# A change to a kernel

A Trainium2 kernel in Tile. Each change is traced through the code before it is run; then its result is given, and at the end why.

## The inputs

From the reference program:

~~~python
kernel_name = 'mk_seq_preln_d1_jaxref_r8_28c167'
~~~

The reference program's inputs, by name, type and shape:

~~~text
L0_attn_hidden_states: float32 [4, 1024, 256]
L0_attn_in_proj_w: float32 [768, 256]
L0_attn_dt_proj_w: float32 [256, 128]
L0_attn_dt_proj_b: float32 [256]
L0_attn_A_log: float32 [256, 32]
L0_attn_D_param: float32 [256]
L0_attn_out_proj_w: float32 [256, 256]
L0_attn_gate_w: float32 [704, 256]
L0_attn_up_w: float32 [704, 256]
L0_attn_down_w: float32 [256, 704]
L0_attn_norm1_w: float32 [256]
L0_attn_norm2_w: float32 [256]
L0_ffn_W1: float32 [1024, 256]
L0_ffn_W2: float32 [256, 1024]
L0_ffn_W3: float32 [1024, 256]
~~~

## The kernel

This version passes the check below.

~~~python
from collections import defaultdict
from contextlib import ExitStack
from functools import partial
import concourse.bass as bass
import concourse.tile as tile
from concourse import mybir
from concourse._compat import with_exitstack
F32 = mybir.dt.float32
AF = mybir.ActivationFunctionType
ALU = mybir.AluOpType
PSUM = bass.MemoryType.PSUM
DRAM = bass.MemoryType.DRAM
P = 128
BATCH, SEQ, DM = 4, 1024, 256
DFF = 704
HID = 1024
T = 512
TT = T // P
EPS = 1e-5
CZ, CXB, CC, CDT = 0, 256, 384, 640
@with_exitstack
def tile_block(ctx: ExitStack, tc: tile.TileContext, a, out):
    nc = tc.nc
    wp = ctx.enter_context(tc.tile_pool(name="w", bufs=1))
    p1 = ctx.enter_context(tc.tile_pool(name="p1", bufs=1))
    p2 = ctx.enter_context(tc.tile_pool(name="p2", bufs=2))
    p3 = ctx.enter_context(tc.tile_pool(name="p3", bufs=3))
    pda = ctx.enter_context(tc.tile_pool(name="pda", bufs=4))
    pub = ctx.enter_context(tc.tile_pool(name="pub", bufs=6))
    sm = ctx.enter_context(tc.tile_pool(name="sm", bufs=4))
    dr = ctx.enter_context(tc.tile_pool(name="dr", bufs=2, space=DRAM))
    ps_b = ctx.enter_context(tc.tile_pool(name="ps_b", bufs=1, space=PSUM))
    ps_x = ctx.enter_context(tc.tile_pool(name="ps_x", bufs=1, space=PSUM))
    ps_y = ctx.enter_context(tc.tile_pool(name="ps_y", bufs=1, space=PSUM))
    ps_m = ctx.enter_context(tc.tile_pool(name="ps_m", bufs=4, space=PSUM))
    ctx.enter_context(tc.manual_schedule())
    def dense_psum():
        return ps_m.tile([P, T], F32, tag="dense", name="dense")
    def load(name, shape, src, queue=nc.sync):
        t = wp.tile(shape, F32, tag=name, name=name)
        queue.dma_start(out=t, in_=src)
        return t
    def load_x(u):
        u["x"] = p3.tile([P, TT, DM], F32, tag="x", name="x")
        b, c = u["b"], u["c"]
        nc.sync.dma_start(
            out=u["x"], in_=a["x"][b, c * T : (c + 1) * T, :].rearrange("(t p) d -> p t d", p=P)
        )
    us = [{"b": b, "c": c} for b in range(BATCH) for c in range(SEQ // T)]
    load_x(us[0])
    n1 = load("n1", [P, 2], a["n1"])
    ident = load("ident", [P, P], a["ident"])
    win = load("win", [P, 2, 768], a["win"].rearrange("(k p) f -> p k f", p=P))
    dtw = load("dtw", [P, DM], a["dtw"])
    dtb = load("dtb", [P, 2], a["dtb"])
    nega = load("nega", [P, 64], a["alog"])
    esel = p3.tile([P, 4, P], F32, tag="si", name="esel")
    nc.sync.dma_start(out=esel, in_=a["esel"])
    n2 = load("n2", [P, 2], a["n2"])
    dpar = load("dpar", [P, 2], a["dpar"])
    rsel = load("rsel", [P, 8, 32], a["rsel"])
    mhalf = wp.tile([P, TT], F32, tag="mhalf", name="mhalf")
    nc.vector.memset(mhalf, -0.5)
    w2h = wp.tile([P, 8, DM], F32, tag="w2h", name="w2h")
    W = {}
    def load_k(name, cols, queue=nc.sync):
        W[name] = load(name, [P, 2, cols], a[name].rearrange("(k p) f -> p k f", p=P), queue)
    def load_wd():
        wd = W["wd"] = wp.tile([P, 6, DM], F32, tag="wd", name="wd")
        nc.sync.dma_start(
            out=wd[:, 0:5, :], in_=a["wd"][0:640, :].rearrange("(k p) f -> p k f", p=P)
        )
        nc.sync.dma_start(out=wd[0:64, 5, :], in_=a["wd"][640:DFF, :])
    def load_first():
        big = W["big"] = p1.tile([P, 8, T], F32, tag="big", name="w2big")
        nc.scalar.dma_start(out=big[:, :, 0:DM], in_=a["w2"].rearrange("(k p) f -> p k f", p=P))
        load_k("wg", 768, nc.scalar)
        load_k("wu", 640, nc.scalar)
        load_k("wo", DM, nc.scalar)
    def load_had():
        W["had"] = load("had", [P, P], a["had"])
    load_x(us[1])
    def wake_pe():
        p = dense_psum()
        for _ in range(3):
            nc.tensor.matmul(p, lhsT=ident, rhs=us[0]["x"][:, 0:2, :], start=True, stop=True)
    def scale_win(lo, hi):
        for k in range(2):
            w = win[:, k, lo:hi]
            nc.vector.tensor_scalar(w, w, n1[:, k : k + 1], None, ALU.mult)
    def scale_k(name, k):
        w = W[name][:, k, :]
        nc.scalar.activation(w, w, AF.Identity, scale=n2[:, k : k + 1])
    def hadamard(step):
        big = W["big"]
        src, dst = big[:, :, 0:DM], big[:, :, DM:T]
        if step % 2:
            src, dst = dst, src
        h = 1 << step
        for lo in range(8):
            if lo & h:
                continue
            nc.gpsimd.tensor_tensor(dst[:, lo, :], src[:, lo, :], src[:, lo + h, :], ALU.add)
            nc.gpsimd.tensor_tensor(dst[:, lo + h, :], src[:, lo, :], src[:, lo + h, :], ALU.subtract)
    def hadamard_end(k):
        pw = dense_psum().rearrange("p (k d) -> p k d", k=2)
        for j in range(2):
            nc.tensor.matmul(
                pw[:, j, :], lhsT=W["had"], rhs=W["big"][:, k + j, DM:T], start=True, stop=True
            )
        nc.scalar.mul(w2h[:, k : k + 2, :], pw, 1.0 / 32.0)
    def row_stats(u, src, ts, centred=True):
        if 0 in ts:
            u["mv"] = sm.tile([P, 2, TT], F32, tag="mv", name="mv")
        for t in ts:
            junk = p1.tile([P, DM], F32, tag="junk", name="junk")
            nm, ms = u["mv"][:, 0, t : t + 1], u["mv"][:, 1, t : t + 1]
            if centred:
                nc.scalar.activation(
                    junk, src[:, t, :], AF.Identity, scale=-1.0 / (16 * DM), accum_out=nm
                )
            nc.scalar.activation(
                junk,
                src[:, t, :],
                AF.Square,
                bias=nm if centred else 0.0,
                scale=1.0 / 16,
                accum_out=ms,
            )
    def row_stats_first(u, src):
        u["mv"] = sm.tile([P, 2, TT], F32, tag="mv", name="mv")
        st = sm.tile([P, TT, 6], F32, tag="st", name="st")
        ag = sm.tile([P, TT, 2], F32, tag="ag", name="ag")
        for t in range(TT):
            nc.vector.bn_stats(st[:, t, :], src[:, t, :])
        for t in range(TT):
            nc.vector.bn_aggr(ag[:, t, :], st[:, t, :])
        nc.vector.tensor_copy(u["mv"][:, 1, :], ag[:, :, 1])
        nc.vector.tensor_scalar(u["mv"][:, 0, :], ag[:, :, 0], -1.0 / 16, None, ALU.mult)
    def rsqrt_eps(dst, var):
        nc.gpsimd.tensor_scalar(dst, var, EPS, 1.0, ALU.add, ALU.mult)
        nc.gpsimd.tensor_tensor(dst, dst, mhalf, ALU.pow)
    def scaled_rows(dst, src, scale, bias, ts):
        for t in ts:
            nc.scalar.activation(
                dst[:, t, :],
                src[:, t, :],
                AF.Identity,
                bias=bias[:, t : t + 1] if bias is not None else 0.0,
                scale=scale[:, t : t + 1],
            )
    def transposes(u, src):
        u["pt"] = [dense_psum() for _ in range(2)]
        for k in range(2):
            for t in range(TT):
                nc.tensor.transpose(
                    u["pt"][k][:, t * P : (t + 1) * P], src[:, t, k * P : (k + 1) * P], ident
                )
    def transposed(u, name, copies=(nc.scalar.copy, nc.scalar.copy)):
        u[name] = p3.tile([P, 2, T], F32, tag="T", name=name)
        for k in range(2):
            copies[k](u[name][:, k, :], u["pt"][k])
    def project(w, col, n, src, dst=None):
        if dst is None:
            dst = dense_psum()
        for k in range(2):
            nc.tensor.matmul(
                dst[:n],
                lhsT=w[:, k, col : col + n],
                rhs=src[:, k, :],
                start=(k == 0),
                stop=(k == 1),
            )
        return dst
    todo = defaultdict(lambda: defaultdict(list))
    def at(tick, lane, fn, *args):
        todo[tick][lane].append(partial(fn, *args))
    def run(tick, lane):
        for fn in todo[tick].pop(lane, ()):
            fn()
    def gated(tick, u, dst, wa, wb, chunks, src, z=None):
        g = [{} for _ in chunks]
        pe_z, act_z = z[0]["z"] if z else (None, None)
        def pe(i, name, w):
            c, n = chunks[i]
            if n < P:
                both = project(W[w], c * P, 2 * n, u[src])
                g[i]["pg"], g[i]["pu"] = both, both[n:]
            else:
                g[i][name] = project(W[w], c * P, n, u[src])
        def silus():
            for i, (_, n) in enumerate(chunks):
                g[i]["si"] = p3.tile([P, T], F32, tag="si", name="si")
                nc.scalar.activation(g[i]["si"][:n], g[i]["pg"][:n], AF.Silu)
            if z:
                act_z(z[1])
        def up(i):
            n = chunks[i][1]
            g[i]["up"] = p3.tile([P, T], F32, tag="up", name="up")
            nc.scalar.copy(g[i]["up"][:n], g[i]["pu"][:n])
        def product(i):
            c, n = chunks[i]
            nc.gpsimd.tensor_tensor(u[dst][:n, c, :], g[i]["si"][:n], g[i]["up"][:n], ALU.mult)
        three = len(chunks) == 3
        steps = [(i, *s) for s in (("pg", wa), ("pu", wb)) for i in range(len(chunks))]
        steps = [s for s in steps if chunks[s[0]][1] == P or s[1] == "pg"]
        late = z and len(steps) == 6
        steps = [(pe, *s) for s in steps]
        if z:
            steps.insert(3, (pe_z, z[1]))
        for k, step in enumerate(steps):
            at(tick + k // 2, "PE", *step)
        at(tick + 1, "ACTend" if three else "ACT", silus)
        at(tick + 2, "ACT", up, 0)
        for i in range(1, len(chunks)):
            if i == 2 and late:
                at(tick + 3, "ACT", up, i)
            else:
                at(tick + 2, "ACTend", up, i)
        at(tick + 2, "POOL", product, 0)
        for i in range(1, len(chunks)):
            at(tick + 3, "POOL", product, i)
    def add_rows(tick, u, lhs, rhs, per_tick, lane="PE"):
        po = {}
        def pe(t):
            if t % 2 == 0:
                po[t // 2] = dense_psum().rearrange("p (t d) -> p t d", t=2)
            left, right = lhs(), rhs()
            n = len(left)
            for k in range(n):
                nc.tensor.matmul(
                    po[t // 2][:, t % 2, :],
                    lhsT=left[k][:, t * P : (t + 1) * P],
                    rhs=right[k],
                    start=(k == 0),
                    stop=(k == n - 1),
                )
        def add(i):
            hr = u["hr"][:, 2 * i : 2 * i + 2, :]
            nc.vector.tensor_tensor(hr, hr, po[i], ALU.add)
        for t in range(TT):
            at(tick + t // per_tick, lane, pe, t)
            if t % 2:
                at(tick + t // per_tick + 1, "DVE", add, t // 2)
    def pre(u, H):
        s = {}
        def small():
            s["small"] = t = sm.tile([P, 4, TT], F32, tag="s", name="s")
            rr, nmr = t[:, 0, :], t[:, 1, :]
            nc.gpsimd.tensor_scalar(rr, u["mv"][:, 1, :], 1.0 + EPS, EPS * EPS, ALU.mult, ALU.add)
            nc.gpsimd.tensor_tensor(rr, rr, mhalf, ALU.pow)
            nc.gpsimd.tensor_tensor(nmr, u["mv"][:, 0, :], rr, ALU.mult)
            nc.gpsimd.tensor_scalar(nmr, nmr, 16.0, None, ALU.mult)
            s["rr"], s["nmr"] = rr, nmr
        def small_end():
            r1, nm1 = (s["small"][:, i, :] for i in (2, 3))
            rsqrt_eps(r1, u["mv"][:, 1, :])
            nc.gpsimd.tensor_tensor(nm1, u["mv"][:, 0, :], r1, ALU.mult)
            nc.gpsimd.tensor_scalar(nm1, nm1, 16.0, None, ALU.mult)
            u["r1"], u["nm1"] = r1, nm1
        def un(ts):
            if 0 in ts:
                s["un"] = p1.tile([P, TT, DM], F32, tag="tok", name="un")
            scaled_rows(s["un"], u["x"], s["rr"], s["nmr"], ts)
        def un_dve(ts):
            for t in ts:
                nc.vector.tensor_scalar(
                    s["un"][:, t, :],
                    u["x"][:, t, :],
                    s["rr"][:, t : t + 1],
                    s["nmr"][:, t : t + 1],
                    ALU.mult,
                    ALU.add,
                )
        def pe_x():
            s["px"] = project(win, CXB, P, u["ut"])
            s["pr"] = project(win, CDT, P, u["ut"])
        def act_x():
            s["xb"] = p2.tile([P, T], F32, tag="tmp", name="xb")
            nc.scalar.copy(s["xb"], s["px"])
            s["raw"] = p2.tile([P, T], F32, tag="tmp", name="raw")
            nc.scalar.copy(s["raw"], s["pr"])
        def dma_xb():
            u["xbd"] = dr.tile([P, T], F32, tag="xbd", name="xbd")
            nc.sync.dma_start(out=u["xbd"], in_=s["xb"])
        def dma_xr(kv):
            if kv == 0:
                u["xr"] = p2.tile([P, 2, T], F32, tag="xr", name="xr")
            for b in range(4):
                rows = u["xbd"][32 * kv + 8 * b : 32 * kv + 8 * b + 8, :]
                nc.sync.dma_start(
                    out=u["xr"][32 * b : 32 * b + 32, kv, :],
                    in_=rows.unsqueeze(0).broadcast_to([4, 8, T]),
                )
        def pe_dt(hs=(0, 1)):
            if 0 in hs:
                s["pv"] = {}
            for h in hs:
                s["pv"][h] = dense_psum()
                nc.tensor.matmul(
                    s["pv"][h], lhsT=dtw[:, h * P : (h + 1) * P], rhs=s["raw"], start=True, stop=True
                )
        def act_dt(h):
            if h == 0:
                s["dt"] = [p2.tile([P, T], F32, tag="dt", name="dt") for _ in range(2)]
                u["dtd"] = dr.tile([2, 32, 4, T], F32, tag="dtd", name="dtd")
                u["ud"] = dr.tile([2, 32, 4, T], F32, tag="ud", name="ud")
            nc.scalar.activation(s["dt"][h], s["pv"][h], AF.Softplus, bias=dtb[:, h : h + 1])
        def dma_dt(h):
            nc.sync.dma_start(out=u["dtd"][h].rearrange("m b t -> b m t"), in_=s["dt"][h])
        def make_u(h, eng):
            s["du"] = p1.tile([P, T], F32, tag="du", name="du")
            eng.tensor_tensor(s["du"], s["dt"][h], u["xr"][:, h, :], ALU.mult)
        def dma_u(h):
            nc.sync.dma_start(out=u["ud"][h].rearrange("m b t -> b m t"), in_=s["du"])
        def pe_c(h):
            s["pc"] = project(win, CC + h * P, P, u["ut"])
        def act_c(h):
            if h == 0:
                u["cd"] = dr.tile([2, P, T], F32, tag="cd", name="cd")
            s["cc", h] = p2.tile([P, T], F32, tag="tmp", name="cc")
            nc.scalar.copy(s["cc", h], s["pc"])
        def dma_c(h):
            nc.sync.dma_start(out=u["cd"][h], in_=s["cc", h])
        def pe_z(h):
            s["pz", h] = project(win, CZ + h * P, P, u["ut"])
        def act_z(h):
            if h == 0:
                u["zs"] = p2.tile([P, 2, T], F32, tag="zs", name="zs")
            nc.scalar.activation(u["zs"][:, h, :], s["pz", h], AF.Silu)
        u["z"] = pe_z, act_z
        def pe_raw():
            s["pr"] = project(win, CDT, P, u["ut"])
        def act_raw():
            s["raw"] = p2.tile([P, T], F32, tag="tmp", name="raw")
            nc.scalar.copy(s["raw"], s["pr"])
        def pe_xb():
            s["px"] = project(win, CXB, P, u["ut"])
        def act_xb():
            s["xb"] = p2.tile([P, T], F32, tag="tmp", name="xb")
            nc.scalar.copy(s["xb"], s["px"])
        def widen():
            wx = p3.tile([P, T], F32, tag="up", name="wx")
            s["wx"] = wx.rearrange("p (k f) -> p k f", k=2)
            for k in range(2):
                nc.gpsimd.tensor_copy(
                    s["wx"][:, k, 0:P].rearrange("p (b j i) -> p b j i", b=4, j=4),
                    win[:, k, CXB : CXB + 32]
                    .rearrange("p (b i) -> p b i", b=4)
                    .unsqueeze(2)
                    .broadcast_to([P, 4, 4, 8]),
                )
                nc.gpsimd.tensor_copy(
                    s["wx"][:, k, P : 2 * P].rearrange("p (n q) -> p n q", q=4),
                    win[:, k, CXB + 64 : CXB + 96].unsqueeze(2).broadcast_to([P, 32, 4]),
                )
        def pe_xr():
            s["pxr"] = project(s["wx"], 0, P, u["ut"])
        def pe_br():
            u["pb"] = ps_b.tile([P, T], F32, tag="b", name="pb")
            project(s["wx"], P, P, u["ut"], u["pb"])
        def copy_xr():
            u["xr"] = p2.tile([P, 2, T], F32, tag="xr", name="xr")
            nc.vector.tensor_copy(u["xr"][:, 0, :], s["pxr"])
        def copy_br():
            u["br", 0] = p1.tile([P, T], F32, tag="br", name="br")
            nc.vector.tensor_copy(u["br", 0], u["pb"])
        def u_first():
            s["du"] = p1.tile([P, T], F32, tag="du", name="du")
            nc.vector.tensor_tensor(s["du"], s["dt"][0], s["pxr"], ALU.mult)
        def spread_first(b, name, src):
            p = u[name, b] = dense_psum()
            rhs = s["dt"][0] if src == "dt" else s["du"]
            nc.tensor.matmul(p, lhsT=esel[:, b, :], rhs=rhs, start=True, stop=True)
        if H == 0:
            at(-20, "DVE", row_stats_first, u, u["x"])
            at(-18, "ACT", un, (0, 1))
            at(-18, "DVE", un_dve, (2, 3))
            at(-18, "DVE", scale_win, CDT, CDT + P)
            at(-18, "DVE", scale_win, CXB, CXB + P)
            at(-19, "POOL", small)
            at(-18, "POOL", widen)
            at(-18, "POOL", small_end)
            at(-17, "PE", lambda: transposes(u, s["un"]))
            at(-17, "ACTend", transposed, u, "ut", (nc.scalar.copy, nc.vector.tensor_copy))
            at(-16, "PE", pe_raw)
            at(-16, "PE", pe_xr)
            at(-16, "DVE", scale_win, CZ, CXB)
            at(-16, "DVE", scale_win, CC, CDT)
            at(-15, "ACT", act_raw)
            at(-14, "PE", pe_dt, (0,))
            at(-14, "PE", pe_br)
            at(-13, "ACT", act_dt, 0)
            at(-13, "DVE", u_first)
            at(-13, "SP", dma_dt, 0)
            at(-13, "SP", dma_u, 0)
            for b in (0, 1):
                at(-12, "PE", spread_first, b, "pdt", "dt")
                at(-12, "PE", spread_first, b, "pu", "du")
            at(-13, "DVE", copy_xr)
            at(-13, "DVE", copy_br)
            at(-2, "PEend", pe_c, 0)
            at(-2, "ACTend", act_c, 0)
            at(-1, "SP", dma_c, 0)
            at(-2, "PEend", spread_first, 2, "pdt", "dt")
            at(-2, "PEend", spread_first, 3, "pdt", "dt")
            at(-2, "PEend", spread_first, 2, "pu", "du")
            at(-1, "PE", spread_first, 3, "pu", "du")
            at(0, "PE", pe_xb)
            at(0, "PE", pe_dt, (1,))
            at(1, "ACT", act_xb)
            at(1, "ACTend", act_dt, 1)
            at(2, "PE", pe_c, 1)
            at(2, "SP", dma_xb)
            at(3, "PE", pe_z, 0)
            at(3, "ACT", act_c, 1)
            at(4, "PE", pe_z, 1)
            at(4, "ACTend", act_z, 0)
            at(4, "ACTend", act_z, 1)
            at(3, "SPend", dma_dt, 1)
            at(3, "SPend", dma_xr, 1)
            at(5, "SPend", dma_c, 1)
            at(7, "POOL", make_u, 1, nc.gpsimd)
            at(9, "SPend", dma_u, 1)
            return
        if H == 32:
            at(0, "ACTend", lambda: row_stats(u, u["x"], (0, 1)))
            at(1, "ACTend", lambda: row_stats(u, u["x"], (2, 3)))
            at(3, "POOL", small)
            at(5, "POOL", small_end)
            at(4, "ACT", un, (0, 1))
            at(5, "ACT", un, (2, 3))
            at(6, "PE", lambda: transposes(u, s["un"]))
            at(6, "ACTend", transposed, u, "ut")
        else:
            at(H - 54, "SP", load_x, u)
            at(H - 45, "ACTend", lambda: row_stats(u, u["x"], (0, 1)))
            at(H - 43, "ACTend", lambda: row_stats(u, u["x"], (2, 3)))
            at(H - 39, "POOL", small)
            at(H - 37, "POOL", small_end)
            at(H - 32, "ACT", un, (0, 1))
            at(H - 31, "ACT", un, (2, 3))
            at(H - 30, "PE", lambda: transposes(u, s["un"]))
            at(H - 30, "ACTend", transposed, u, "ut")
        at(H - 24, "PE", pe_x)
        at(H - 23, "ACT", act_x)
        at(H - 22, "SP", dma_xb)
        at(H - 19, "SPend", dma_xr, 0)
        at(H - 17, "SPend", dma_xr, 1)
        at(H - 16, "PE", pe_dt)
        at(H - 16, "PE", pe_c, 0)
        if H == 32:
            for h in range(2):
                at(H - 11, "PE", pe_z, h)
                at(H - 11, "ACTend", act_z, h)
        at(H - 15, "ACT", act_dt, 0)
        at(H - 15, "ACT", act_dt, 1)
        at(H - 14, "ACT", act_c, 0)
        at(H - 13, "POOL", make_u, 0, nc.gpsimd)
        at(H - 13, "SPend", dma_dt, 0)
        at(H - 11, "SPend", dma_c, 0)
        at(H - 11, "SPend", dma_u, 0)
        at(H - 10, "PE", pe_c, 1)
        at(H - 9, "ACT", act_c, 1)
        at(H - 1, "SPend", dma_c, 1)
        at(H + 5, "SPend", dma_dt, 1)
        at(H + 5, "POOL", make_u, 1, nc.gpsimd)
        at(H + 7, "SPend", dma_u, 1)
    def post(u, E, other):
        s = {}
        def hr(ts):
            if 0 in ts:
                u["hr"] = p2.tile([P, TT, DM], F32, tag="hr", name="hr")
            scaled_rows(u["hr"], u["x"], u["r1"], u["nm1"], ts)
        def small2():
            t = sm.tile([P, 2, TT], F32, tag="s2", name="s2")
            r3 = t[:, 1, :]
            rsqrt_eps(r3, u["mv"][:, 1, :])
            s["r3"] = r3
        def small3():
            t = sm.tile([P, 2, TT], F32, tag="s2", name="s2")
            nm, r4 = t[:, 0, :], t[:, 1, :]
            nm16, var = u["mv"][:, 0, :], u["mv"][:, 1, :]
            rsqrt_eps(r4, var)
            nc.gpsimd.tensor_tensor(nm, nm16, r4, ALU.mult)
            nc.gpsimd.tensor_scalar(nm, nm, 16.0, None, ALU.mult)
            s["r4"], s["nm"] = r4, nm
        def hn(scale, bias):
            s["tok"] = p1.tile([P, TT, DM], F32, tag="tok", name="hn")
            scaled_rows(s["tok"], u["hr"], s[scale], s[bias] if bias else None, range(TT))
        def big(name):
            u[name] = p1.tile([P, 8, T], F32, tag="big", name=name)
        def store():
            b, c = u["b"], u["c"]
            nc.sync.dma_start(
                out=out[b, c * T : (c + 1) * T, :].rearrange("(t p) d -> p t d", p=P), in_=u["hr"]
            )
        at(E + 3, "ACT", hr, (0, 1))
        at(E + 4, "ACT", hr, (2, 3))
        add_rows(
            E + 3,
            u,
            lambda: [u["yt"][:, k, :] for k in range(2)],
            lambda: [W["wo"][:, k, :] for k in range(2)],
            4,
            "PEend",
        )
        at(E + 5, "ACTend", lambda: row_stats(u, u["hr"], (0, 1), False))
        at(E + 6, "ACTend", lambda: row_stats(u, u["hr"], (2, 3), False))
        at(E + 7, "POOL", small2)
        at(E + 8, "ACT", hn, "r3", None)
        at(E + 9, "PE", lambda: transposes(u, s["tok"]))
        at(E + 9, "ACTend", transposed, u, "ht")
        at(E + 9, "POOL", lambda: nc.gpsimd.tensor_tensor(u["hr"], u["hr"], u["x"], ALU.add))
        at(E + 10, "PE", big, "m")
        sizes = [min(P, DFF - c * P) for c in range(6)]
        chunks = list(enumerate(sizes))
        for i in range(2):
            gated(E + 10 + 3 * i, u, "m", "wg", "wu", chunks[3 * i : 3 * i + 3], "ht",
                  (other, i) if other else None)
        add_rows(
            E + 18,
            u,
            lambda: [u["m"][:n, c, :] for c, n in enumerate(sizes)],
            lambda: [W["wd"][:n, c, :] for c, n in enumerate(sizes)],
            1,
        )
        at(E + 20, "ACTend", lambda: row_stats(u, u["hr"], (0, 1)))
        at(E + 22, "ACTend", lambda: row_stats(u, u["hr"], (2, 3)))
        at(E + 23, "POOL", small3)
        at(E + 24, "ACT", hn, "r4", "nm")
        at(E + 25, "PE", lambda: transposes(u, s["tok"]))
        at(E + 25, "ACTend", transposed, u, "xt")
        at(E + 26, "PE", big, "g")
        chunks8 = [(c, P) for c in range(8)]
        for i in range(3):
            gated(E + 26 + 3 * i, u, "g", "w1", "w3", chunks8[3 * i : 3 * i + 3], "xt")
        add_rows(
            E + 36,
            u,
            lambda: [u["g"][:, c, :] for c in range(8)],
            lambda: [w2h[:, c, :] for c in range(8)],
            1,
        )
        at(E + 43, "SPend", store)
    an = nega.rearrange("p (h j b a) -> p h j b a", h=2, j=4, b=4)
    NQ = 16 * len(us)
    qs = [
        {"u": us[q // 16], "h": q // 8 % 2, "j": q // 2 % 4, "g": q % 2, "n": q % 16}
        for q in range(NQ)
    ]
    def spread(s, dst, src, b0=0, n=4):
        m = 8 * s["j"] + 4 * s["g"]
        rows = s["u"][src][s["h"], m : m + 4, b0 : b0 + n].rearrange("q b t -> q (b t)")
        nc.sync.dma_start(
            out=dst.rearrange("p b t -> p (b t)"),
            in_=rows.unsqueeze(0).broadcast_to([32, 4, n * T]),
        )
    def dma_da(q):
        s = qs[q]
        s["da"] = pda.tile([P, 4, T], F32, tag="da", name="da")
        spread(s, s["da"], "dtd")
    def dma_ub(q, half):
        s = qs[q]
        s["ub", half] = pub.tile([P, 2, T], F32, tag="ub", name="ub")
        spread(s, s["ub", half], "ud", 2 * half, 2)
    def dma_br(q):
        u, h = qs[q]["u"], qs[q]["h"]
        u["br", h] = p1.tile([P, T], F32, tag="br", name="br")
        nc.sync.dma_start(
            out=u["br", h],
            in_=u["xbd"][64 + 32 * h : 96 + 32 * h, :].unsqueeze(1).broadcast_to([32, 4, T]),
        )
    def dma_cr(q):
        s = qs[q]
        if s["g"]:
            s["cr"] = qs[q - 1]["cr"]
            return
        s["cr"] = p2.tile([P, T], F32, tag="cr", name="cr")
        src = s["u"]["cd"][s["h"], 32 * s["j"] : 32 * s["j"] + 32, :]
        nc.sync.dma_start(out=s["cr"], in_=src.unsqueeze(1).broadcast_to([32, 4, T]))
    def exp(q, b):
        s = qs[q]
        if q == 0 and b == 0:
            s["da"] = pda.tile([P, 4, T], F32, tag="da", name="da")
        da = s["da"][:, b, :]
        nc.scalar.activation(
            da,
            da if q else s["u"]["pdt", b],
            AF.Exp,
            scale=an[:, s["h"], s["j"], b, s["g"] : s["g"] + 1],
        )
    def carry_of(s):
        return s["u"]["carry"][:, s["h"], s["j"], :, s["g"]]
    def copy_b(q):
        u, h = qs[q]["u"], qs[q]["h"]
        u["pb"] = ps_b.tile([P, T], F32, tag="b", name="pb")
        nc.scalar.copy(u["pb"], u["br", h])
    def times_b(q, b0):
        s = qs[q]
        u = s["u"]
        if q == 0:
            s["bx"] = ps_x.tile([P, 2, T], F32, tag="bx", name="bx")
            for i in range(2):
                nc.vector.tensor_tensor(s["bx"][:, i, :], u["pu", b0 + i], u["br", 0], ALU.mult)
            return
        s["bx"] = ps_x.tile([P, 2, T], F32, tag="bx", name="bx")
        nc.vector.tensor_tensor(
            s["bx"], s["ub", b0 // 2], u["pb"].unsqueeze(1).broadcast_to([P, 2, T]), ALU.mult
        )
    def scan(q, b):
        s = qs[q]
        u = s["u"]
        da = s["da"][:, b, :]
        start = 0.0 if u["c"] == 0 else carry_of(s)[:, b : b + 1]
        nc.vector.tensor_tensor_scan(da, da, s["bx"][:, b % 2, :], start, ALU.mult, ALU.add)
    def times_c(q):
        s = qs[q]
        u = s["u"]
        if u["c"] == 0:
            if s["n"] == 0:
                kept = p2.tile([P, 2, 4, 4, 2], F32, tag="carry", name="carry")
                u["carry"] = us[us.index(u) + 1]["carry"] = kept
            nc.gpsimd.tensor_copy(carry_of(s), s["da"][:, :, T - 1])
        nc.gpsimd.tensor_tensor(
            s["da"], s["da"], s["cr"].unsqueeze(1).broadcast_to([P, 4, T]), ALU.mult
        )
    def sum_states(q):
        s = qs[q]
        u = s["u"]
        first, last = s["n"] % 8 == 0, s["n"] % 8 == 7
        if first:
            u["py"] = ps_y.tile([P, T], F32, tag="y", name="py")
        for b in range(4):
            nc.tensor.matmul(
                u["py"][32 * b : 32 * b + 32, :],
                lhsT=rsel[:, 2 * s["j"] + s["g"], :],
                rhs=s["da"][:, b, :],
                start=first,
                stop=last,
            )
        if last:
            at(2 * q + 4, "DVE", y_dx, u, s["h"])
            at(2 * q + 5, "POOL0", y_z, u, s["h"])
    def y_dx(u, h):
        if h == 0:
            u["yt"] = p3.tile([P, 2, T], F32, tag="T", name="yt")
        nc.vector.scalar_tensor_tensor(
            u["yt"][:, h, :], u["xr"][:, h, :], dpar[:, h : h + 1], u["py"], ALU.mult, ALU.add
        )
    def y_z(u, h):
        nc.gpsimd.tensor_tensor(u["yt"][:, h, :], u["yt"][:, h, :], u["zs"][:, h, :], ALU.mult)
    for k, u in enumerate(us):
        pre(u, 32 * k)
    for k, u in enumerate(us):
        post(u, 32 * k + 32, us[k + 2] if k + 2 < len(us) else None)
    def weights_ready():
        nc.scalar.activation(nega, nega, AF.Exp)
        nc.vector.tensor_scalar(nega, nega, -1.0, None, ALU.mult)
    at(-20, "PE", wake_pe)
    at(-18, "ACTend", load_first)
    at(-17, "ACTend", weights_ready)
    at(-2, "DVE", times_b, 0, 0)
    at(-2, "SP", dma_da, 1)
    at(-1, "SPend", dma_cr, 0)
    at(-1, "SPend", dma_cr, 1)
    loads = [
        (5, load_had),
        (9, load_wd),
        (15, load_k, "w1", HID),
        (21, load_k, "w3", HID),
    ]
    for t, *f in loads:
        at(t, "SPend", *f)
    for k in range(2):
        at(13 + k, "ACTend", scale_k, "wg", k)
        at(15 + k, "ACTend", scale_k, "wu", k)
    for i in range(3):
        at(-16 + i, "POOL", hadamard, i)
    for i in range(4):
        at(10 + i, "PE", hadamard_end, 2 * i)
    for q in range(8, NQ, 8):
        at(2 * q - 8, "SPend", dma_br, q)
        at(2 * q - 1, "ACTb", copy_b, q)
    def has(q):
        return 0 <= q < NQ
    tick = min(todo)
    while todo:
        q, half = divmod(tick, 2)
        run(tick, "PE")
        run(tick, "ACT")
        if has(q) and tick:
            times_b(q, 2 * half)
        run(tick, "ACTb")
        if has(q + 1):
            for b in (2 * half, 2 * half + 1):
                exp(q + 1, b)
        if has(q):
            scan(q, 2 * half)
        run(tick, "DVE")
        if has(q):
            scan(q, 2 * half + 1)
        run(tick, "POOL0")
        if half == 0 and has(q - 1):
            times_c(q - 1)
        run(tick, "POOL")
        if half == 1 and has(q - 1):
            sum_states(q - 1)
        run(tick, "PEend")
        run(tick, "ACTend")
        run(tick, "SP")
        for x in range(2, 6) if tick == -1 else (tick + 6,):
            if tick >= -1 and has(x // 2):
                dma_ub(*divmod(x, 2))
        if half == 1 and q >= -1:
            if has(q + 3):
                dma_da(q + 3)
            if has(q + 2) and q >= 0:
                dma_cr(q + 2)
        run(tick, "SPend")
        assert not todo[tick], (tick, list(todo[tick]))
        del todo[tick]
        tick += 1
def _laid_out(i):
    import numpy as np
    b, j, r = np.meshgrid(np.arange(4), np.arange(4), np.arange(8), indexing="ij")
    half = (32 * j + 8 * b + r).reshape(-1)
    order = np.concatenate([half, P + half])
    def cols(v):
        return v.reshape(2, P).T
    rsel = np.zeros((32, 4, 8, 32), np.float32)
    for m in range(8):
        for q in range(4):
            rsel[:, q, m, 4 * m + q] = 1.0
    esel = np.zeros((P, 4, 32, 4), np.float32)
    for k in range(4):
        for q in range(4):
            esel[32 * k + q, k, :, q] = 1.0
    esel = esel.reshape(P, 4, P)
    had = np.ones((1, 1), np.float32)
    while had.shape[0] < P:
        had = np.block([[had, had], [had, -had]])
    w = {k.split("_", 2)[2]: v for k, v in i.items()}
    win = w["in_proj_w"].T
    laid = {
        "x": w["hidden_states"],
        "win": np.concatenate([win[:, order], win[:, 256:]], axis=1),
        "dtw": w["dt_proj_w"].T[:, order],
        "dtb": cols(w["dt_proj_b"][order]),
        "alog": w["A_log"].reshape(64, 4, 32).transpose(2, 1, 0).reshape(P, 64),
        "dpar": cols(w["D_param"][order]),
        "wo": w["out_proj_w"].T[order],
        "wg": np.concatenate([w["gate_w"].T, w["up_w"].T[:, 640:]], axis=1),
        "wu": w["up_w"].T[:, :640],
        "wd": w["down_w"].T,
        "n1": cols(w["norm1_w"]),
        "n2": cols(w["norm2_w"]),
        "w1": w["W1"].T,
        "w2": w["W2"].T,
        "w3": w["W3"].T,
        "ident": np.eye(P, dtype=np.float32),
        "rsel": rsel.reshape(P, 8, 32),
        "had": had.astype(np.float32),
        "esel": esel,
    }
    return {k: np.ascontiguousarray(v) for k, v in laid.items()}
def kernel(**inputs):
    import concourse.bacc as bacc
    import numpy as np
    from concourse.bass_utils import run_bass_kernel_spmd
    laid = _laid_out({k: np.asarray(v) for k, v in inputs.items()})
    nc = bacc.Bacc("TRN2", target_bir_lowering=False, num_devices=1)
    aps = {
        k: nc.dram_tensor(f"in_{k}", v.shape, mybir.dt.from_np(v.dtype), kind="ExternalInput").ap()
        for k, v in laid.items()
    }
    out = nc.dram_tensor("out_0", (BATCH, SEQ, DM), F32, kind="ExternalOutput").ap()
    with tile.TileContext(nc) as tc:
        tile_block(tc, aps, out)
    r = run_bass_kernel_spmd(nc, [{f"in_{k}": v for k, v in laid.items()}], core_ids=[0])
    return r.results[0]["out_0"]
~~~

## The check

Each version is built for the chip and then run in the instruction-level simulator with its race detector on. The run must end, and the outputs must be finite and agree with the reference within bounds. A version can fail by a data race, a semaphore race, a deadlock, NaN or inf, wrong values, a read of memory that it has not written, or a refusal by the build. The simulator fills memory that was never written with NaN and refuses most reads of bytes that still belong to an earlier tile. Tile gives a tile its slot at its first write; tiles of one tag take their slots in the order in which the code first writes them, while other ready work may be reordered; a deadlock over slots is found when the kernel is built.

## Change 1, to the kernel above

~~~diff
--- before.py
+++ after.py
@@ -220,7 +220,7 @@
         at(tick + 2, "POOL", product, 0)
         for i in range(1, len(chunks)):
             at(tick + 3, "POOL", product, i)
-    def add_rows(tick, u, lhs, rhs, per_tick, lane="PE"):
+    def add_rows(tick, u, lhs, rhs, per_tick, lane="PE", on_pool=False):
         po = {}
         def pe(t):
             if t % 2 == 0:
@@ -238,10 +238,22 @@
         def add(i):
             hr = u["hr"][:, 2 * i : 2 * i + 2, :]
             nc.vector.tensor_tensor(hr, hr, po[i], ALU.add)
+        def evict(i):
+            ev = p3.tile([P, T], F32, tag="up", name="ev")
+            po[i] = ev.rearrange("p (t d) -> p t d", t=2), po[i]
+            nc.scalar.copy(*po[i])
+        def add_pool(i):
+            hr = u["hr"][:, 2 * i : 2 * i + 2, :]
+            nc.gpsimd.tensor_tensor(hr, hr, po[i][0], ALU.add)
         for t in range(TT):
             at(tick + t // per_tick, lane, pe, t)
             if t % 2:
-                at(tick + t // per_tick + 1, "DVE", add, t // 2)
+                after = tick + t // per_tick + 1
+                if on_pool:
+                    at(after, "ACTend", evict, t // 2)
+                    at(after + 1, "POOL", add_pool, t // 2)
+                else:
+                    at(after, "DVE", add, t // 2)
     def pre(u, H):
         s = {}
         def small():
@@ -516,7 +528,7 @@
         sizes = [min(P, DFF - c * P) for c in range(6)]
         chunks = list(enumerate(sizes))
         for i in range(2):
-            gated(E + 10 + 3 * i, u, "m", "wg", "wu", chunks[3 * i : 3 * i + 3], "ht",
+            gated(E + 10 + 4 * i, u, "m", "wg", "wu", chunks[3 * i : 3 * i + 3], "ht",
                   (other, i) if other else None)
         add_rows(
             E + 18,
@@ -541,6 +553,7 @@
             lambda: [u["g"][:, c, :] for c in range(8)],
             lambda: [w2h[:, c, :] for c in range(8)],
             1,
+            on_pool=u is not us[-1],
         )
         at(E + 43, "SPend", store)
     an = nega.rearrange("p (h j b a) -> p h j b a", h=2, j=4, b=4)
~~~

### Trace

**1. Diff, hunk by hunk.**
- `add_rows` gains `on_pool=False`.
- New `evict(i)` takes an `ev` tile (p3, tag "up", 3 slots, [128,512] F32) and copies a PSUM "dense" tile into it on ScalarE. New `add_pool(i)` adds that tile into `u["hr"]` on GpSimd.
- The adds go to "ACTend" at `after` plus "POOL" at `after + 1` when `on_pool` is set, otherwise to "DVE" as before.
- `gated` for the second half of "m" starts at E + 14 for i=1 instead of E + 13. This touches the dense tiles (ps_m, 4 slots), "si", "up" and `u["m"]`.
- The last `add_rows` (g times w2h) passes `on_pool` for all units but the last.

**2. New operands.** `po[i] = ev.rearrange(...), po[i]` evaluates the right side first, so the tuple holds (SBUF view, PSUM view). `nc.scalar.copy(*po[i])` therefore copies PSUM to SBUF, [128,2,256] on both sides. `add_pool` reads `po[i][0]`, which is SBUF, and `hr`, also SBUF. The Trainium skill's PSUM page says GpSimd cannot touch PSUM, and no PSUM operand reaches it here. The lambda and list forms are unaffected. Legal.

**3. Times of the evicted adds.** With tick = E+36 and per_tick 1, t=1 gives after = E+38 and t=3 gives after = E+40. The matmul for t=1 is issued at E+37 and for t=3 at E+39. The evictions run at E+38 and E+40, and the pool adds at E+39 and E+41. `at(E + 43, "SPend", store)` comes after both. Could "up" run out of slots? Offsets E+38..E+41 are 6..9 of the next unit, whose own `up` starts at its E+12. The previous `up` tiles (E+34) are consumed by products at E+34 and E+35. At most two `ev` tiles are live against 3 slots. This closes.

**4. Does `m` still finish before its readers?** Group i=1 has chunks 3, 4, 5 with n = 128, 128, 64. `product(0)` is at E+16 and products 1 and 2 are at E+17. `add_rows(E + 18, ...)` reads `m` from E+18. All six chunks are written first, with one tick to spare.

**5. "si" and "up" of the moved group.** Group 0 writes si at E+11 and multiplies at E+12 and E+13. Group 1 writes si at E+15. Group 0's `up` tiles are written at E+12, E+12 and E+13. No more than three are live. Fine.

**6. Dense slots: group 0 with z.** Steps two per tick: pg0, pg1 at E+10; pg2, z at E+11; pu0, pu1 at E+12; pu2 at E+13. Four are live at E+11, and `silus` with `act_z` at E+11 "ACTend" reads all four. `up` 0 and 1 run at E+12, and `up` 2 at E+13 "ACT". Never above 4.

**7. Dense slots: group 1 with z, now.** The steps are pg3, pg4, pg5, z, pu3, pu4, because chunk 5 has n=64 and its "pg" projection makes one 128-row tile holding both halves. So pg3, pg4 are at E+14, pg5 and z at E+15, and pu3, pu4 at E+16. `silus` at E+15 "ACTend" reads pg3, pg4, the lower half of tile 5, and z. The upper half, `g[i]["pu"] = both[n:]`, is read by `up(2)`. `late` is false since len(steps) is 5, so that read is at E+16 "ACTend". Tile 5 thus stays live through E+16's PE lane.

**8. Who else uses dense at E+16?** Take unit 0: E = 32, so E+16 = 48. Unit 2 has H = 64, and its `pre` puts `at(H - 16, "PE", pe_dt)` and `at(H - 16, "PE", pe_c, 0)` at tick 48. That is two `dense_psum()` tiles plus one. Their readers are `act_dt` 0 and 1 at H-15 = 49 "ACT" and `act_c` at H-14 = 50 "ACT". Before the change pu3 and pu4 were at tick 47 and the last `up` at 47 "ACTend", so tick 48 began with none of them held.

**9. Tick 48 by hand.** All `pre` calls fill `todo` before the `post` calls, so the PE lane of tick 48 is pe_dt, pe_c, pu3, pu4.
- At entry: tile 5 live, 3 slots free.
- pv0, pv1, pc take the 3 slots: 4 live.
- pu3 first write: needs a fifth slot.

The four occupants are released by `up(2)` (48 ACTend), `act_dt` 0 and 1 (49) and `act_c` (50).

**10. Could ScalarE get to one of those?** The tick-48 "ACT" lane holds `at(tick + 2, "ACT", up, 0)`, the copy of pu3. It stands before `up(2)` and before all tick-49 work in ScalarE's stream. The Trainium skill's PSUM page describes the ScalarE queue as strict FIFO. The cycle is: pu3's matmul waits for a slot; every slot waits for a later ScalarE read; those reads stand behind `up(0)`, which waits for pu3's matmul.

**11. Might the builder reorder ScalarE work?** The kernel enters `tc.manual_schedule()`, and its body is not printed. The lane layout points to code order: startup holds exactly four dense tiles at ticks -12, -2 and 0, and the steady loop exactly four at E+11. If ScalarE work were freely reordered, `act_dt` could go first and free a slot. The name and the exact packing speak against that.

**12. Dense count around the evictions.** po0 is live E+36..E+38 and po1 E+38..E+40 "ACTend". At E+40 a later unit's `pe_x` adds two: 3 live. At E+41 transposes bring 4 with po1 gone. At E+36 the next unit's two wo tiles plus po0 make 3. These fit.

**13. Weighing.** The eviction path is legal and fits its slots. The one-tick move puts pu3 and pu4 onto the tick where three dense tiles for unit 2 are already taken and tile 5 is unread, needing six slots of four. The slot cycle at tick 48 is fixed in code order and should be found during the build, before any data is computed. The forecast is a deadlock, with the doubt lying in the unseen reordering rule.

Verdict before the run: it deadlocks (chance of passing: 7 in 100).

### Result

The version deadlocked.

~~~text
DeadlockException: Deadlock detected!
Tile dense_1229 (needed by I-1230, InstMatmult from kernel.py::167) is waiting for a slot of tag 'dense' (without tag= or offset=, a tile's tag is its name) of pool 'ps_m' (bufs=4); all of that tag's slots are held by dense_1189, dense_1222, dense_1224, dense_1226.
Tile da_1271 (needed by I-1272, InstDMACopy from kernel.py::568) is waiting for a slot of tag 'da' (without tag= or offset=, a tile's tag is its name) of pool 'pda' (bufs=4); all of that tag's slots are held by da_1074, da_1124, da_1165, da_1216.
If the tiles on a line above must be live at the same time, raise bufs= for their tag or give some of them another tag.
  line 791, in kernel: with tile.TileContext(nc) as tc:
~~~

## Trying a fix

Step 9 found it: dense_1229 is likely pu3's tile, dense_1189 chunk 5's joint tile, and dense_1222, dense_1224 and dense_1226 pv0, pv1 and pc; the da line likely follows. Tick 48 must need two tiles fewer; moving pe_dt to H - 15 keeps the new spacing.

~~~diff
--- before.py
+++ after.py
@@ -460,5 +460,5 @@
         at(H - 19, "SPend", dma_xr, 0)
         at(H - 17, "SPend", dma_xr, 1)
-        at(H - 16, "PE", pe_dt)
+        at(H - 15, "PE", pe_dt)
         at(H - 16, "PE", pe_c, 0)
         if H == 32:
~~~

Tick 48 now holds chunk 5's tile, pc, pu3 and pu4: four of four. Its ScalarE copies free all but pc, so tick 49 holds pc, pv0 and pv1, and act_dt still follows in that tick's ACT lane. At tick 50 pc meets only the first po tile. The raw tile stays until pe_dt, before cc at H - 9 needs its slot. The risk is the exact packing at 48 and an eviction fault hidden so far. Chance of passing: 88 in 100.

The patched version passed the check.

The pass confirms that moving `pe_dt` one tick cures the fault for the check with `4 * i` and `on_pool` kept; the patched version was not run on a chip, and the eviction was not tested alone. "must need two tiles fewer" is false: by the code, one fewer suffices, since `up(0)` frees pu3's slot for pu4. Given up is the tick between `pe_dt` and `act_dt(0)`; for `H == 32`, where no earlier unit's `gated` group meets `pe_dt`, the move was not needed.

## Why change 1 failed

The deciding rule is that a tile waits until a slot of its tag is free, so at least one holder's release must be able to come without waiting for the new tile's write; here all four releases stand behind `up(0)`, the new tile's reader, in ScalarE's stream. The message shows the wait; the count and the lane order come from the code.

Before the change, `3 * i` put pu3, pu4 and the last `up` reads one tick ahead of `pe_dt` and `pe_c`, so those two found the slots released.

On a chip. The build stops while the instructions are being ordered, so no program exists and nothing reaches a chip.

The trace in hindsight. Steps 7 to 10 decided it and hold. Step 4's order holds, but its "one tick to spare" does not: the last products stand at E+17, the last tick before `add_rows` reads `m` at E+18. Step 11 inferred from the lane layout that ScalarE work keeps code order, since the body of `tc.manual_schedule()` is not printed; the failing result settles only that no reordering rescued this case. Step 13's "needing six slots of four" counts the tick's tiles without letting pu4 reuse pu3's slot; the deadlock needs only the fifth. The patched version keeps `on_pool`, so steps 2, 3 and 12 are borne out in the simulator as far as one pass can.

To carry over. When a group of steps is moved by a tick in a hand-laid schedule, recount each shared tag on the new tick over all units, in queueing order, and check whether every holder's release stands behind the write of the first tile that needs the extra slot, or behind work that waits for that write.
